# A change to a kernel

A Trainium2 kernel in raw Bass. Each change is traced through the code before it is run; then its result is given, and at the end why.

## The inputs

From the reference program:

~~~python
kernel_name = 'mk_decoder_preln_d1_seqx_r8_5bf762'
~~~

The reference program's inputs, by name, type and shape:

~~~text
x: float32 [32, 128, 128]
ctx_1024: float32 [32, 128, 128]
fside_Bx16xSxS2_0: float32 [32, 16, 128, 128]
fside_SxS2_0: float32 [128, 128]
mask_BxS2_bf0: bool [32, 128]
L0_attn_Wq: float32 [128, 128]
L0_attn_Wk: float32 [128, 128]
L0_attn_Wv: float32 [128, 128]
L0_attn_Wf: float32 [128, 256]
L0_attn_g_norm_w: float32 [32]
L0_attn_Wo: float32 [128, 128]
L0_xattn_Wq: float32 [128, 128]
L0_xattn_bq: float32 [128]
L0_xattn_Wk: float32 [128, 128]
L0_xattn_bk: float32 [128]
L0_xattn_Wv: float32 [128, 128]
L0_xattn_bv: float32 [128]
L0_xattn_Wo: float32 [128, 128]
L0_xattn_bo: float32 [128]
L0_ffn_wi: float32 [512, 128]
L0_ffn_bi: float32 [512]
L0_ffn_wo: float32 [128, 512]
L0_ffn_bo: float32 [128]
L0_ffn_lora_A: float32 [8, 16, 128]
L0_ffn_lora_B: float32 [8, 512, 16]
L0_ffn_gate_w: float32 [8, 128]
L0_ffn_gate_b: float32 [8]
~~~

## The kernel

This version passes the check below. Parts that the changes do not touch are left out, as marked.

~~~python
import concourse.bass as bass
from concourse import mybir
from contextlib import ExitStack
B, T, D = 32, 128, 128
GH, GK, GM = 4, 32, 64
XH, XD = 16, 8
XG = 4
NI = XH // XG
F, E, R = 512, 8, 16
FC = F // 128
PAIRS = B // 2
GROUP = 4
# ... lines 13 to 16 left out
def need(engine, semaphore, count):
    if isinstance(count, int) and count <= 0:
        return
    engine.wait_ge(semaphore, count)
# ... lines 21 to 27 left out
def decoder(nc, x, ctx_in, fside, amask, kmask, g_wq, g_wk, g_wv, g_wf, g_norm, g_wo,
            x_wq, x_bq, x_wk, x_bk, x_wv, x_bv, x_wo, x_bo,
            wi, bi, wo, bo, lora_a, lora_b, gate_w, gate_b, out):
    fp32, fp32r, u8 = mybir.dt.float32, mybir.dt.float32r, mybir.dt.uint8
    ALU, ACT, AX = mybir.AluOpType, mybir.ActivationFunctionType, mybir.AxisListType
    stack = ExitStack()
    with stack:
        def sb(name, shape, dt=fp32):
            return stack.enter_context(nc.sbuf_tensor(name, shape, dt))
        def sem(name):
            return stack.enter_context(nc.semaphore(name))
        X = sb("X", [128, B, D])
        ident = sb("ident", [128, 128])
        ones = sb("ones", [128, 128])
        minus_half = sb("minus_half", [128, 16])
        eps_tile = sb("eps_tile", [128, 16])
        stats = sb("stats", [128, GROUP, 6])
        meanvar = sb("meanvar", [128, GROUP, 2])
        vareps = sb("vareps", [128, GROUP])
        rstd = sb("rstd", [128, GROUP])
        g_wqkf = sb("g_wqkf", [128, 512])
        g_wv_sb = sb("g_wv_sb", [128, 128])
        g_wo_raw = sb("g_wo_raw", [128, 128])
        g_wo_sb = sb("g_wo_sb", [128, 128])
        g_norm_col = sb("g_norm_col", [128, 1])
        mask_a = sb("mask_a", [128, 128])
        mask_b = sb("mask_b", [128, 128])
        tri_centred = sb("tri_centred", [128, 128])
        head_mask = sb("head_mask", [128, 2])
        neg_mean = sb("neg_mean", [128, GROUP])
        lower = sb("lower", [128, GROUP])
# ... lines 59 to 70 stand in the diff
        half_mask = sb("half_mask", [128, 128])
        amask_sb = sb("amask_sb", [128, 128])
        kmask_sb = sb("kmask_sb", [128, B * 128], u8)
        la_raw = sb("la_raw", [128, 128])
        gw_raw = sb("gw_raw", [E, 128])
        woT = sb("woT", [128, FC, 128])
        laT = sb("laT", [128, 128])
        gwT = sb("gwT", [128, E])
        bi_col = sb("bi_col", [128, FC])
        neg_bi = sb("neg_bi", [128, FC])
        fbo_row = sb("fbo_row", [1, 128])
        twos = sb("twos", [1, 128])
        f_bias = sb("f_bias", [128, 128])
        gb_sb = sb("gb_sb", [128, E])
        before = sb("before", [128, E, E])
        P = sb("c_P", [128, 2, XH, 128])
        spare = P[:].rearrange("p q (n c) t -> p (q n) c t", c=FC)
        x_w_raw, wi_raw, lb_raw, wo_raw, bi_wide = (spare[:, k, :, :] for k in range(5))
        HIGH, LOW = 0, 1
        PASSES = ((HIGH, HIGH), (HIGH, LOW), (LOW, HIGH))
        NT = GROUP * 128
        xs = sb("xs", [128, 2, 2, NT], fp32r)
# ... lines 93 to 99 stand in the diff
            n = 1
            for k in shape[1:]:
                n *= k
            part = shared[:, at[0]:at[0] + n]
            at[0] += n
            assert at[0] <= SHARED
            names = "abcde"[:len(shape) - 1]
            if len(names) == 1:
                return part
            return part.rearrange(f"p ({' '.join(names)}) -> p {' '.join(names)}", **dict(zip(names, shape[1:])))
        banks = stack.enter_context(nc.psum_tensor("banks", [128, 8, 512], fp32))
        s_x = [sem(f"x_loaded{i}") for i in range(4)]
        s_gw = sem("slot_weights_loaded")
        s_xw = sem("cross_weights_loaded")
        s_fw = sem("expert_weights_loaded")
        s_km = sem("key_mask_loaded")
        s_ident = sem("identity_made")
        s_masks = sem("slot_masks_made")
        s_const = sem("constants_made")
        s_passed = sem("waits_passed")
        s_cstep = sem("constant_step")
        s_wT = sem("weights_transposed")
        s_wcopy = sem("transposed_weights_copied")
        s_dconst = sem("vector_constants_made")
        x_d = x.rearrange("b t d -> t b d")
        out_d = out.rearrange("b t d -> t b d")
        XC = B // 4
        def bank(i):
            return banks[:, i, :]
        def setup_sync(sp):
            sp.dma_start(X[:, 0:XC, :], x_d[:, 0:XC, :]).then_inc(s_x[0], 16)
            for src, lo in ((g_wq, 0), (g_wk, 128), (g_wf, 256)):
                sp.dma_start(g_wqkf[:, lo:lo + src.shape[1]], src).then_inc(s_gw, 16)
            sp.dma_start(g_wv_sb[:], g_wv).then_inc(s_gw, 16)
            sp.dma_start(g_wo_raw[:], g_wo).then_inc(s_gw, 16)
            for h in range(GH):
# ... lines 136 to 144 stand in the diff
            for c in range(FC):
                sp.dma_start(lb_raw[:, c, :].rearrange("p (e r) -> p e r", r=R),
                             lora_b[:, c * 128:(c + 1) * 128, :].rearrange("e p r -> p e r")).then_inc(s_fw, 16)
            sp.dma_start(la_raw[:], lora_a.rearrange("e r d -> (e r) d")).then_inc(s_fw, 16)
            sp.dma_start(gw_raw[:], gate_w).then_inc(s_fw, 16)
            for c in range(FC):
                sp.dma_start(bi_col[:, c:c + 1], bi[c * 128:(c + 1) * 128, None]).then_inc(s_fw, 16)
            sp.dma_start(fbo_row[:], bo[None, :]).then_inc(s_fw, 16)
            sp.dma_start(gb_sb[:], gate_b[None, :].broadcast_to([128, E])).then_inc(s_fw, 16)
            for c in range(1, 4):
                sp.dma_start(X[:, c * XC:(c + 1) * XC, :], x_d[:, c * XC:(c + 1) * XC, :]).then_inc(s_x[c], 16)
            sp.dma_start(kmask_sb[:], kmask.rearrange("b s -> (b s)")[None, :].broadcast_to([128, B * 128])).then_inc(s_km, 16)
        GW, XW, FW = 16 * 9, 16 * 9, 16 * (2 + FC + 2 + FC + 2)
        pool_steps = [0]
        def pool_step(pool, ins):
            pool_steps[0] += 1
            ins.then_inc(s_cstep, 1)
            pool.wait_ge(s_cstep, pool_steps[0])
        def fill(pool, *tiles):
            for tile, value in tiles:
                pool_step(pool, nc.gpsimd.memset(tile[:], value))
        def keep(pool, m, op, base, pattern, per_partition, other=0.0):
            pool_step(pool, nc.gpsimd.affine_select(out=m[:], in_=m[:], compare_op=op, fill=other, base=base,
                                                    pattern=pattern, channel_multiplier=per_partition))
        def in_block(pool, m, heads, width):
            keep(pool, m, ALU.is_ge, 0, [[-width, heads]], 1)
            keep(pool, m, ALU.is_ge, width - 1, [[width, heads]], -1)
# ... lines 172 to 175 left out
        def setup_slot_masks(pool):
            fill(pool, (tri_centred, 1.0 / GATE_DIV), (head_mask, 1.0), (mask_a, -float(GK) ** -0.5), (mask_b, -1.0))
            for m in (tri_centred, mask_a, mask_b):
                keep(pool, m, ALU.is_ge, 0, [[1, 128]], -1)
            pool_step(pool, nc.gpsimd.tensor_scalar(tri_centred[0:T // 2, :], tri_centred[0:T // 2, :], -1.0 / GATE_DIV, None,
                                                    ALU.add))
            for g in range(2):
                rows = head_mask[64 * g:64 * g + 64, :]
                keep(pool, rows, ALU.is_ge, 0, [[-GK, 2]], 1)
                keep(pool, rows, ALU.is_ge, GK - 1, [[GK, 2]], -1)
            pool.sem_inc(s_masks, 1)
        def setup_constants(pool):
            fill(pool, (ones, 1.0), (twos, 2.0), (vp, 0.0), (in_head, 1.0), (before, 1.0))
            keep(pool, before, ALU.is_gt, 0, [[1, E], [-1, E]], 0)
            in_block(pool, in_head, XH, XD)
            pool.sem_inc(s_const, 1)
        def turn_weights(pieces):
            for place, weight, unit in pieces:
                last = nc.tensor.transpose(place, weight, unit)
            last.then_inc(s_wT, 1)
        def setup_tensor_0(pe):
            pe.wait_ge(s_xw, XW)
            turn_weights((bank(6)[:, 128 * i:128 * i + 128], x_w_raw[:, i, :], ident[:]) for i in range(4))
        def setup_tensor_1(pe):
            pe.wait_ge(s_fw, FW)
            turn_weights((bank(7)[:, 128 * c:128 * c + 128], wi_raw[:, c, :], ident[:]) for c in range(FC))
            pe.wait_ge(s_wcopy, 1)
            turn_weights((bank(6)[:, 128 * c:128 * c + 128], wo_raw[:, c, :], ident[:]) for c in range(FC))
            turn_weights((bank(4)[:, 128 * c:128 * c + 128], lb_raw[:, c, :], ident[:]) for c in range(FC))
            turn_weights(((bank(5)[:, 0:128], la_raw[:], ident[:]), (bank(5)[:, 128:128 + E], gw_raw[:], ident[0:E, 0:E])))
        def setup_tensor_2(pe):
            pe.wait_ge(s_const, 1)
# ... lines 208 to 220 stand in the diff
            act.wait_ge(s_wT, 3)
            nc.scalar.copy(woT[:].rearrange("p i d -> p (i d)"), bank(6)).then_inc(s_wcopy, 1)
            act.wait_ge(s_wT, 4)
            nc.scalar.copy(lb_s[:, HIGH, :], bank(4)).then_inc(s_wcopy, 1)
            act.wait_ge(s_wT, 5)
            nc.scalar.copy(laT[:], bank(5)[:, 0:128])
            nc.scalar.copy(gwT[:], bank(5)[:, 128:128 + E]).then_inc(s_wcopy, 1)
        def setup_scalar_2(act):
            act.wait_ge(s_wT, 6)
            nc.scalar.copy(x_bias[:], bank(6)[:, 0:128])
            nc.scalar.copy(f_bias[:], bank(6)[:, 128:256]).then_inc(s_wcopy, 1)
        def setup_vector(dve):
            dve.wait_ge(s_const, 1)
            dve.wait_ge(s_gw, GW)
            nc.vector.tensor_scalar(g_wo_sb[:], g_wo_raw[:], g_norm_col[:], float(GK) ** 0.5, ALU.mult,
                                    ALU.mult).then_inc(s_dconst, 1)
# ... lines 237 to 243 stand in the diff
            for c in range(FC):
                last = nc.vector.tensor_scalar(bi_wide[:, c, :], ones[:], bi_col[:, c:c + 1], None, ALU.mult)
            last.then_inc(s_dconst, 1)
            dve.wait_ge(s_wcopy, 2)
            nc.vector.tensor_tensor(wi_s[:, LOW, :], bank(7), wi_s[:, HIGH, :], ALU.subtract).then_inc(s_dconst, 1)
            dve.wait_ge(s_wcopy, 4)
            nc.vector.tensor_tensor(lb_s[:, LOW, :], bank(4), lb_s[:, HIGH, :], ALU.subtract).then_inc(s_dconst, 1)
        xn = carve([128, 2, 128])
        xT = carve([128, 2, 2, 128])
        qkT = carve([128, 2, 2, 2, 128])
        qbd = carve([128, 2, 2, 2, 128])
        Ep = carve([128, 2, 2, 256])
        sp_ = carve([128, 2, 2, 256])
        spT = carve([128, 2, 2, 2, 128])
        vS = carve([128, 2, 2, 128])
        Am = carve([128, 2 * GH, 128])
        lg = carve([128, 2 * GH, GM])
        mx = carve([128, 2 * GH])
        rs = carve([128, 2, 2 * GH])
        pp = carve([128, 2, 256])
        ppT = carve([128, 2, 2, 2, 128])
        Bm = carve([128, 2 * GH, 128])
        un = carve([128, 2, 256])
        sq = carve([128, 256])
        ss = carve([128, 2 * GH])
        rt = carve([128, 2 * GH])
        rr = carve([128, 2 * GH])
        ss2 = carve([128, 2 * GH])
        on = carve([128, 2 * GH, GK])
# ... lines 273 to 278 left out
        G = {n: sem("g_" + n) for n in (
            "stats", "aggr", "vareps", "rstd", "lower", "neg", "xn", "xTp", "xT", "z", "abs", "exp1", "ln", "ls", "sig", "dec",
# ... lines 281 to 283 left out
        def bc(ap, n):
            return ap[:, None, :].broadcast_to([128, n, ap.shape[1]])
        def inner(ap, n):
            return ap[:, :, None].broadcast_to([128, ap.shape[1], n])
        def gsa_tensor(pe, t, par, gate, turn, intra, mix, finish, ahead, weigh=None):
            def x_turned():
                need(pe, G["xn"], t + 1)
                need(pe, G["sT"], t - 1)
                need(pe, G["onT"], t - 3)
                for b in range(2):
                    last = nc.tensor.transpose(bank(2)[:, 128 * b:128 * b + 128], xn[:, b, :], ident[:])
# ... lines 295 to 327 left out
            def attention():
# ... lines 329 to 331 left out
                for b in range(2):
                    for g in range(2):
                        rows = slice(64 * g, 64 * g + 64)
                        last = nc.tensor.matmul(bank(4 + g)[:, 256 * b:256 * b + 256], qkT[rows, q, 1, b, :],
                                                qbd[rows, q, b, :, :].rearrange("p h t -> p (h t)"), start=True, stop=True)
# ... lines 337 to 354 left out
            def slot_mix():
# ... lines 356 to 359 left out
                for b in range(2):
                    for c in range(2):
                        for half in range(2):
                            rows, i = slice(64 * half, 64 * half + 64), 2 * b + c
                            last = nc.tensor.matmul(bank(6 + half)[:, 128 * i:128 * i + 128], spT[rows, q, b, c, :],
                                                    ppT[rows, q, b, c, :], start=True, stop=True)
# ... lines 366 to 411 left out
        def gsa_normalise(act, p):
            need(act, G["neg"], p + 1)
            need(act, G["xTp"], p)
            for b in range(2):
                last = nc.scalar.activation(xn[:, b, :], X[:, 2 * p + b, :] if isinstance(p, int) else
                                            X[:, bass.ds(2 * p + b, 1), :].rearrange("p a d -> p (a d)"),
                                            ACT.Identity, bias=neg_mean[:, b:b + 1], scale=rstd[:, b:b + 1])
            last.then_inc(G["xn"], 1)
        def gsa_scalar(act, t, par, gate, turn, intra, mix, finish, ahead, weigh=None):
            def x_turned():
                need(act, G["xTp"], t + 1)
                need(act, G["vp"], t - 1)
                nc.scalar.copy(xT[:, par, :, :], bank(2)[:, 0:256].rearrange("p (b t) -> p b t", b=2)).then_inc(G["xT"], 1)
# ... lines 425 to 428 left out
            def exps():
                need(act, G["abs"], t + 1)
                nc.scalar.activation(wk[:], wk[:], ACT.Exp, scale=-1.0).then_inc(G["exp1"], 1)
            def logs():
                need(act, G["exp1"], t + 1)
                nc.scalar.activation(wk[:], wk[:], ACT.Ln, bias=1.0).then_inc(G["ln"], 1)
# ... lines 435 to 439 left out
            def decays():
# ... lines 441 to 443 left out
                nc.scalar.activation(dec[:].rearrange("p b m -> p (b m)"), LS[:, 1, :], ACT.Exp, scale=1.0 / GATE_DIV).then_inc(G["dec"], 1)
            def decay_exps():
# ... lines 446 to 451 left out
                nc.scalar.activation(csum, csum, ACT.Exp, scale=-1.0).then_inc(G["eminus"], 1)
            def values():
# ... lines 454 to 456 left out
                nc.scalar.copy(vS[:, q, :, :], bank(3)[:, 0:256].rearrange("p (b v) -> p b v", b=2)).then_inc(G["v"], 1)
            def s_turned():
# ... lines 459 to 461 left out
                nc.scalar.copy(spT[:, q, :, :, :].rearrange("p b c t -> p (b c t)"), bank(2)).then_inc(G["sT"], 1)
# ... lines 463 to 465 left out
            def weights_turned():
# ... lines 467 to 469 left out
                nc.scalar.copy(ppT[:, q, :, :, :].rearrange("p b c t -> p (b c t)"), bank(7)).then_inc(G["ppT"], 1)
            def outputs():
# ... lines 472 to 474 left out
                nc.scalar.copy(un[:, q, :], bank(6)[:, 0:256]).then_inc(G["un"], 1)
            def outputs_turned():
# ... lines 477 to 479 left out
                nc.scalar.copy(onT[:].rearrange("p b t -> p (b t)"), bank(2)[:, 0:256]).then_inc(G["onT"], 1)
# ... lines 481 to 508 left out
        def gsa_stats(dve, p):
            need(dve, G["aggr"], 2 * p)
            for b in range(2):
                nc.vector.bn_stats(stats[:, b, :], X[:, 2 * p + b, :]).then_inc(G["stats"], 1)
            need(dve, G["neg"], p)
            hold(dve, G["stats"], 2 * p + 2, s_passed)
            for b in range(2):
                nc.vector.bn_aggr(meanvar[:, b, :], stats[:, b, :]).then_inc(G["aggr"], 1)
        def gsa_vector(dve, t, par, gate, turn, intra, mix, finish, ahead, sums=None, squares=None):
# ... lines 518 to 525 left out
            def silu():
# ... lines 527 to 529 left out
                nc.vector.tensor_tensor(qkT[:, q, :, :, :].rearrange("p w b t -> p (w b t)"), bank(0), sg[:],
                                        ALU.mult).then_inc(G["silu"], 1)
            def slots():
# ... lines 533 to 536 left out
                nc.vector.scalar_tensor_tensor(sp_[:, q, :, :].rearrange("p b m -> p (b m)"),
                                               dec[:].rearrange("p b m -> p (b m)"), 1.0, bank(3),
                                               ALU.subtract, ALU.mult).then_inc(G["s"], 1)
            def causal_attention():
# ... lines 541 to 543 left out
                nc.vector.tensor_tensor(Am[:], banks[:, 4:6, :].rearrange("p a (h t) -> p (a h) t", t=128),
                                        bc(mask_a[:], 2 * GH), ALU.mult).then_inc(G["am"], 1)
            def slot_logits():
# ... lines 547 to 549 left out
                nc.vector.tensor_tensor(lgp, lgp, Ep[:, q, :, :].rearrange("p b (h m) -> p (b h) m", m=GM), ALU.mult).then_inc(G["lgts"], 1)
            def slot_maxima():
# ... lines 552 to 557 left out
                nc.vector.tensor_tensor(lg[:], lgp, inner(mx[:], GM), ALU.subtract).then_inc(G["shift"], 1)
# ... lines 559 to 562 left out
            def causal_mix():
# ... lines 564 to 566 left out
                nc.vector.tensor_tensor(Bm[:], banks[:, 6:8, :].rearrange("p a (h t) -> p (a h) t", t=128),
                                        bc(mask_b[:], 2 * GH), ALU.mult).then_inc(G["bm"], 1)
# ... lines 569 to 601 left out
        def gsa_rstd(pool, p):
            need(pool, G["aggr"], 2 * (p + 1))
            need(pool, G["rstd"], p)
            need(pool, G["neg"], p)
            nc.gpsimd.tensor_tensor(lower[:, 0:2], meanvar[:, 0:2, 0], minus_one[:, 0:2], ALU.mult).then_inc(G["lower"], 1)
            nc.gpsimd.tensor_tensor(vareps[:, 0:2], meanvar[:, 0:2, 1], eps_tile[:, 0:2], ALU.add).then_inc(G["vareps"], 1)
            need(pool, G["lower"], p + 1)
            need(pool, G["vareps"], p + 1)
            need(pool, G["xn"], p)
            nc.gpsimd.tensor_tensor(rstd[:, 0:2], vareps[:, 0:2], minus_half[:, 0:2], ALU.pow).then_inc(G["rstd"], 1)
            need(pool, G["rstd"], p + 1)
            nc.gpsimd.tensor_tensor(neg_mean[:, 0:2], lower[:, 0:2], rstd[:, 0:2], ALU.mult).then_inc(G["neg"], 1)
        def gsa_pool(pool, t, par, gate, turn, intra, mix, finish, ahead, norms=None):
            def heads_apart():
# ... lines 616 to 620 left out
                nc.gpsimd.tensor_tensor(qbd[:, q, :, :, :], queries, heads, ALU.mult).then_inc(G["qbd"], 1)
            def squares():
# ... lines 623 to 625 left out
                nc.gpsimd.tensor_tensor(sq[:], un[:, q, :], un[:, q, :], ALU.mult).then_inc(G["sq"], 1)
            def floors():
# ... lines 628 to 630 left out
                nc.gpsimd.tensor_tensor(rt[:], rs[:, q, :], rs[:, q, :], ALU.mult).then_inc(G["rt"], 1)
                need(pool, G["rt"], p + 1)
                nc.gpsimd.tensor_tensor(rt[:], rt[:], slot_eps[:, 0:2 * GH], ALU.mult).then_inc(G["rt1"], 1)
# ... lines 634 to 642 left out
            def outputs_normalised():
# ... lines 644 to 646 left out
                nc.gpsimd.tensor_tensor(on[:], un[:, q, :].rearrange("p (h v) -> p h v", v=GK), inner(rr[:], GK),
                                        ALU.mult).then_inc(G["on"], 1)
            def slot_weights():
                p, q = t - 2, par
                need(pool, G["p"], p + 1)
                need(pool, G["ppTp"], p)
                nc.gpsimd.tensor_tensor(pp[:].rearrange("p b m -> p (b m)"), lg[:].rearrange("p h m -> p (h m)"),
                                        Ep[:, q, :, :].rearrange("p b m -> p (b m)"), ALU.mult).then_inc(G["pp"], 1)
            def roots_ahead():
                gsa_rstd(pool, t + 1)
            if ahead:
                roots_ahead()
            if turn:
                heads_apart()
            if intra:
                slot_weights()
            if mix:
                squares()
            if mix if norms is None else norms:
                floors()
                root()
                outputs_normalised()
        def gsa_peeled(tick, t):
            tick(t, t % 2, *(0 <= t - k < PAIRS for k in (0, 1, 2, 3, 4, -1)))
        def gsa_loop(engine, tick):
            with engine.Fori(6, PAIRS - 2, 2) as t:
                tick(t, 0, True, True, True, True, True, True)
                tick(t + 1, 1, True, True, True, True, True, True)
        ctxb = sb("c_ctx", [128, 2, 128])
        fs = sb("c_fside", [128, 2, XH, 128])
# ... lines 677 to 685 stand in the diff
        rsx = sb("c_sum", [128, 2, XH])
        rc = sb("c_recip", [128, XH])
# ... lines 688 to 699 stand in the diff
        SCORE_BANKS = (1, 4, 5, 6)
        FIRST_BANKS = (0, 1, 5, 4)
        def first_batches(n):
            return isinstance(n, int) and n < 2
        def score_bank(n, i):
            return bank((FIRST_BANKS if first_batches(n) else SCORE_BANKS)[i])
        def x_masks(dve, k):
            need(dve, C["fm"], k)
            km = kmask_sb[:, bass.ds(k * T, T)]
            nc.vector.scalar_tensor_tensor(cm[:], km, -3.0e38, half_mask[:], ALU.mult, ALU.add).then_inc(C["cm"], 1)
        def x_biases(pool, k, m, q):
            need(pool, C["cm"], k + 1)
            need(pool, s_fs[q], 32 * (m + 1))
            need(pool, C["tt"], 4 * k - 4)
            nc.gpsimd.tensor_tensor(fm[:, q, :, :], fs[:, q, :, :], bc(cm[:], XH), ALU.add).then_inc(C["fm"], 1)
        def x_tensor(pe, m, q, norm, project, scores, attend, finish):
# ... lines 716 to 729 stand in the diff
                need(pe, s_ctx[q], 16 * (m + 2))
                need(pe, C["x2"], n - 1)
                need(pe, C["v"], n + 1)
                if first_batches(n + 1):
                    need(pe, C["tt"], 4 * n + 5)
                nc.tensor.transpose(bank(0)[:, 0:128], xn2[:], ident[:])
                nc.tensor.transpose(bank(0)[:, 128:256], ctxb[:, q, :], ident[:]).then_inc(C["Tp"], 1)
            def reciprocals_turned():
                need(pe, C["rx"], n)
                need(pe, C["oT"], n - 1)
# ... lines 740 to 750 stand in the diff
                if finish:
# ... lines 752 to 758 stand in the diff
                if i == 1:
                    need(pe, C["ptA"], n)
                else:
                    need(pe, C["ptD"], 3 * n + max(0, i - 1))
                for j in range(XG):
                    last = nc.tensor.transpose(bank(2 + i % 2)[:, 128 * j:128 * j + 128], P[:, q, XG * i + j, :], ident[:])
                last.then_inc(C["pt"], 1)
            def mix_values():
                need(pe, C["ptD"], 3 * n)
                need(pe, C["ptA"], n)
                need(pe, C["RT"], n)
                need(pe, C["v"], n)
                for j in range(XG):
                    for i in range(NI):
                        last = nc.tensor.matmul(bank(7)[32 * i:32 * i + 32, 0:128],
                                                vp[:, o, VPAD * i + 32 * j:VPAD * i + 32 * j + 32],
                                                PTs[:, o, i, 128 * j:128 * j + 128], start=(j == 0), stop=(j == XG - 1))
                last.then_inc(C["pv"], 1)
            if scores:
                all_scores()
            if project:
                inputs_turned()
            if finish:
                reciprocals_turned()
            if attend:
                weights_turned(0)
                weights_turned(1)
            if project:
                queries_keys()
            if finish:
                mix_values()
            if attend:
                weights_turned(2)
            if scores or finish:
                outputs_values()
            if attend:
                weights_turned(3)
        def x_scalar(act, m, q, norm, project, scores, attend, finish):
            n = 2 * m + q
            o = 1 - q
            def exps(batch, par, i):
                need(act, C["tt"], 4 * batch + i + 1)
                for h in range(XG * i, XG * i + XG):
                    last = nc.scalar.activation(P[:, par, h, :], P[:, par, h, :], ACT.Exp, bias=mn[:, par, h:h + 1], scale=-1.0,
                                                accum_out=rsx[:, par, h:h + 1])
                last.then_inc(C["ex"], 1)
# ... lines 805 to 819 stand in the diff
                nc.scalar.copy(RT[:], bank(7)[:, 0:128]).then_inc(C["RT"], 1)
            def weights_turned():
                need(act, C["pt"], 4 * n + 4)
                need(act, C["pv"], n - 1)
                nc.scalar.copy(PTs[:, q, 3, :], bank(3)).then_inc(C["ptA"], 1)
            if attend:
                exps(n, q, 1)
            if project:
                inputs_turned()
            if finish:
                reciprocals_turned()
            if attend:
                exps(n, q, 2)
            if project:
                queries_keys()
            if attend:
                exps(n, q, 3)
            if scores:
                exps(n + 1, o, 0)
            if attend:
                weights_turned()
        def x_row(m, q, k):
            n = 2 * m + q + k
            return X[:, n, :] if isinstance(n, int) else X[:, bass.ds(n, 1), :].rearrange("p a d -> p (a d)")
        def x_vector(dve, m, q, norm, project, scores, attend, finish):
            n = 2 * m + q
            o = 1 - q
            def score(i):
                need(dve, C["fm"], n + 2)
                need(dve, C["pt"], 4 * n - 3 + i)
                hold(dve, C["sc"], 4 * n + i + 5, s_passed)
                for j in range(XG):
                    h = XG * i + j
                    last = nc.vector.tensor_tensor_reduce(out=P[:, o, h, :], in0=score_bank(n + 1, i)[:, 128 * j:128 * j + 128],
                                                          in1=fm[:, o, h, :], scale=-2.0, scalar=3.0e38, op0=ALU.add,
                                                          op1=ALU.min, accum_out=mn[:, o, h:h + 1])
                last.then_inc(C["tt"], 1)
            def statistics():
                need(dve, C["xn"], n + 3)
                need(dve, C["aggr"], n + 3)
                nc.vector.bn_stats(stats[:, 0, :], x_row(m, q, 3)).then_inc(C["stats"], 1)
            def aggregates():
                need(dve, C["vareps"], n + 3)
                hold(dve, C["stats"], n + 4, s_passed)
                nc.vector.bn_aggr(meanvar[:, 0, :], stats[:, 0, :]).then_inc(C["aggr"], 1)
            def normalise():
                need(dve, C["rstd"], n + 4)
                need(dve, C["Tp"], n + 3)
                nc.vector.tensor_scalar(xn2[:], x_row(m, q, 3), meanvar[:, 0, 0:1], rstd[:, 0:1],
                                        ALU.subtract, ALU.mult).then_inc(C["xn"], 1)
            def outputs():
                need(dve, C["pv"], n)
                need(dve, C["yv"], n + 1)
                nc.vector.tensor_tensor(oTs[:], bank(7)[:, 0:128], RT[:], ALU.mult).then_inc(C["oT"], 1)
# ... lines 874 to 880 left out
            def reciprocals_spread():
                need(dve, C["rc"], n + 1)
                need(dve, C["Rp"], n)
                nc.vector.tensor_copy(rx[:], inner(rc[:], XD)).then_inc(C["rx"], 1)
            def add_to_stream():
                need(dve, C["yv"], n + 2)
                need(dve, C["xbias"], n)
                nc.vector.tensor_tensor(x_row(m, q, -1), bank(0)[:, 0:128], x_row(m, q, -1), ALU.add).then_inc(C["x2"], 1)
            def values():
                need(dve, C["yv"], n + 2)
                need(dve, C["pv"], n)
                dst = vp[:, o, :].rearrange("p (i j w) -> p i j w", i=NI, j=XG)[:, :, :, 0:XD]
                nc.vector.tensor_copy(dst, bank(0)[:, 128:256].rearrange("p (i j d) -> p i j d", i=NI, j=XG)).then_inc(C["v"], 1)
# ... lines 894 to 906 left out
            if scores:
                score(2)
            if finish:
                outputs()
            if scores:
                score(3)
            if attend:
                weights_turned(2)
            if scores:
                values()
            if finish:
                add_to_stream()
            if attend:
                reciprocals()
                reciprocals_spread()
            if norm:
                normalise()
        def x_pool(pool, m, q, norm, project, scores, attend, finish):
            n = 2 * m + q
            def output_bias():
                need(pool, C["xn"], n + 3)
                nc.gpsimd.tensor_tensor(x_row(m, q, 2), x_row(m, q, 2), x_bias[:], ALU.add).then_inc(C["xbias"], 1)
            def roots():
                need(pool, C["aggr"], n + 4)
                need(pool, C["rstd"], n + 3)
                nc.gpsimd.tensor_tensor(vareps[:, 0:1], meanvar[:, 0, 1:2], eps_tile[:, 0:1], ALU.add).then_inc(C["vareps"], 1)
                need(pool, C["vareps"], n + 4)
# ... lines 934 to 942 stand in the diff
                if project:
                    keys_apart()
                    output_bias()
                return
            if project:
                output_bias()
                x_biases(pool, n + 2, m + 1, q)
                keys_apart()
            if norm:
                roots()
        def x_peeled(step, n):
            step(n // 2, n % 2, *(0 <= n + k < B for k in (3, 2, 1, 0, -1)))
        def x_loop(engine, step):
            with engine.Fori(1, B // 2 - 2, 1) as m:
                step(m, 0, True, True, True, True, True)
                step(m, 1, True, True, True, True, True)
        def x_loads(sp):
            def load(m, q):
                n = 2 * m + q
                need(sp, C["Tp"], n - 1)
                sp.dma_start(ctxb[:, q, :], ctx_in[bass.ds(n, 1)].rearrange("o s d -> (o s) d")).then_inc(s_ctx[q], 16)
                need(sp, C["fm"], n - 1)
                bias = fside[bass.ds(n, 1)].rearrange("o h t s -> (o t) h s")
                for half in range(2):
                    rows = slice(64 * half, 64 * half + 64)
                    sp.dma_start(fs[rows, q, :, :], bias[rows, :, :]).then_inc(s_fs[q], 16)
            load(0, 0)
            load(0, 1)
            with sp.Fori(1, B // 2, 1) as m:
                load(m, 0)
                load(m, 1)
        at[0] = 0
# ... lines 975 to 995 left out
        M = {n: sem("f_" + n) for n in (
            "stats", "aggr", "vareps", "rstd", "xn", "Tp", "xT", "lg", "up", "uT", "l0", "mx", "sh", "ex", "fl", "gt", "eq",
            "eq2", "sum", "rank", "top", "et", "num", "den", "rden", "vs", "hot1", "hot", "hp", "um", "i1", "r1", "i2", "h",
            "y", "out", "bias", "added",
            "x_high", "x_low", "u_high", "u_low")}
        s_out = [sem(f"stored{i}") for i in range(2)]
        def f_tensor(pe, m, q, norm, route, expert):
            t = 2 * m + q
            def x_turned():
                need(pe, M["xn"], t + 1)
# ... lines 1006 to 1008 left out
                last.then_inc(M["Tp"], 1)
# ... lines 1010 to 1071 left out
        def f_scalar(act, m, q, norm, route, expert):
            t = 2 * m + q
            p = t - 1
            def relu(c):
                need(act, M["i1"], FC * p + c + 1)
                need(act, M["h"], FC * (p - 1) + c + 1)
                nc.scalar.activation(r1[:, c, :], bank(2 + c % 2), ACT.Relu, bias=bi_col[:, c:c + 1]).then_inc(M["r1"], 1)
            def x_turned():
                need(act, M["Tp"], t + 1)
                need(act, M["x_low"], t - 1)
                nc.scalar.copy(xT3[:, q, :], bank(1)).then_inc(M["xT"], 1)
            def x_high():
                need(act, M["xT"], t + 1)
                need(act, M["i1"], FC * (t - 1))
                nc.scalar.copy(xs[:, q, HIGH, :], xT3[:, q, :]).then_inc(M["x_high"], 1)
            def lora_inner():
                need(act, M["up"], t + 1)
                need(act, M["u_low"], t)
                nc.scalar.copy(uT[:], bank(1)).then_inc(M["uT"], 1)
                need(act, M["uT"], t + 1)
                need(act, M["um"], t)
                nc.scalar.copy(us[:, HIGH, :], uT[:]).then_inc(M["u_high"], 1)
# ... lines 1094 to 1111 left out
        def f_vector(dve, m, q, norm, route, expert):
# ... lines 1113 to 1120 left out
            def statistics():
                need(dve, M["aggr"], GROUP * (t + 1))
                src = x3(1)
                for b in range(GROUP):
                    nc.vector.bn_stats(stats[:, b, :], src[:, b, :]).then_inc(M["stats"], 1)
                need(dve, M["vareps"], t + 1)
                hold(dve, M["stats"], GROUP * (t + 2), s_passed)
                for b in range(GROUP):
                    nc.vector.bn_aggr(meanvar[:, b, :], stats[:, b, :]).then_inc(M["aggr"], 1)
            def normalise():
                need(dve, M["rstd"], t + 2)
                need(dve, M["Tp"], t + 1)
                src = x3(1)
                for b in range(GROUP):
                    last = nc.vector.tensor_scalar(xn3[:, b, :], src[:, b, :], meanvar[:, b, 0:1], rstd[:, b:b + 1],
                                                   ALU.subtract, ALU.mult)
                last.then_inc(M["xn"], 1)
            def logits():
                need(dve, M["lg"], t + 1)
                step(nc.vector.tensor_tensor(lgt[:], bank(4)[:, 0:GROUP * E].rearrange("p (b e) -> p b e", e=E),
                                             bc(gb_sb[:], GROUP), ALU.add), "l0")
                step(nc.vector.tensor_reduce(rmx[:], lgt[:], AX.X, ALU.max), "mx")
                step(nc.vector.tensor_tensor(lgt[:], lgt[:], inner(rmx[:], E), ALU.subtract), "sh")
            def ranks():
# ... lines 1145 to 1152 left out
                step(nc.vector.tensor_tensor(tf, tf, flat, ALU.mult), "eq2")
# ... lines 1154 to 1156 left out
            def choices():
                need(dve, M["rank"], t + 1)
                need(dve, M["hp"], t)
                wide = inner(rank[:], R)
# ... lines 1161 to 1164 left out
            def gates():
                step(nc.vector.tensor_scalar(top[:], rank[:], 2.0, None, ALU.is_lt), "top")
                step(nc.vector.tensor_tensor(top[:], top[:], ex[:].rearrange("p b e -> p (b e)"), ALU.mult), "et")
# ... lines 1168 to 1172 left out
                need(dve, M["bias"], t - 1)
                nc.vector.tensor_tensor(vs[:, q, :], num[:], rden[:], ALU.mult).then_inc(M["vs"], 1)
            def chosen_inner():
# ... lines 1176 to 1178 left out
                for w in range(2):
                    for part in (HIGH, LOW):
                        last = nc.vector.tensor_tensor(um[:, q, w, part, :], bank(5 + w), us[:, part, :], ALU.mult)
# ... lines 1182 to 1187 left out
            def add_to_stream():
# ... lines 1189 to 1192 left out
                for b in range(GROUP):
                    last = nc.vector.scalar_tensor_tensor(y3[:, o, b, :], bank(7)[:, 128 * b:128 * b + 128], vs[:, o, b:b + 1],
                                                          old[:, b, :], ALU.mult, ALU.add)
# ... lines 1196 to 1218 left out
        def f_pool(pool, m, q, norm, route, expert):
            t = 2 * m + q
            def roots():
                need(pool, M["aggr"], GROUP * (t + 2))
                need(pool, M["rstd"], t + 1)
                nc.gpsimd.tensor_tensor(vareps[:], meanvar[:, :, 1], eps_tile[:, 0:GROUP], ALU.add).then_inc(M["vareps"], 1)
                need(pool, M["vareps"], t + 2)
                need(pool, M["xn"], t + 1)
                nc.gpsimd.tensor_tensor(rstd[:], vareps[:], minus_half[:, 0:GROUP], ALU.pow).then_inc(M["rstd"], 1)
# ... lines 1228 to 1233 left out
            def output_bias():
                need(pool, M["vs"], t + 1)
                need(pool, M["added"], t)
                nc.gpsimd.tensor_tensor(gated_bias[:], bc(f_bias[:], GROUP), inner(vs[:, q, :], 128), ALU.mult).then_inc(M["bias"], 1)
                need(pool, M["bias"], t + 1)
# ... lines 1239 to 1253 left out
        def f_stores(sp):
            for q in range(2):
                sp.sem_inc(s_out[q], 16)
            with sp.Fori(0, GROUPS // 2, 1) as m:
                for q in range(2):
                    g = 2 * m + q
                    sp.wait_ge(M["out"], g + 1)
                    sp.dma_start(out_d[:, bass.ds(GROUP * g, GROUP), :], y3[:, q, :, :]).then_inc(s_out[q], 16)
            for q in range(2):
                sp.wait_ge(s_out[q], 16 * (GROUPS // 2 + 1))
        blk = stack.enter_context(nc.Block())
        @blk.sync
        def _(sp):
            setup_sync(sp)
            x_loads(sp)
            f_stores(sp)
        @blk.gpsimd
        def _(pool):
# ... lines 1272 to 1286 left out
            pool.wait_ge(G["xn"], PAIRS)
            x_peeled(cross, -3)
            gsa_peeled(gsa, PAIRS)
            pool.wait_ge(s_xw, XW)
            pool.wait_ge(s_wcopy, 6)
# ... lines 1292 to 1305 left out
            pool.wait_ge(C["xn"], B)
# ... lines 1307 to 1316 left out
        def _(act):
# ... lines 1318 to 1335 left out
            act.wait_ge(s_xw, XW)
# ... lines 1337 to 1362 left out
        def _(dve):
# ... lines 1364 to 1385 left out
            dve.wait_ge(G["xn"], PAIRS)
# ... lines 1387 to 1402 left out
            dve.wait_ge(C["xn"], B)
# ... lines 1404 to 1415 left out
        def _(pe):
# ... lines 1417 to 1426 left out
            pe.wait_ge(s_wcopy, 5)
# ... lines 1428 to 1430 left out
            pe.wait_ge(s_wcopy, 6)
# ... lines 1432 to 1475 left out
def kernel(**inputs):
# ... lines 1477 to 1486 left out
    out = nc.dram_tensor("out_dram", (B, T, D), _mybir.dt.float32, kind="ExternalOutput").ap()
# ... lines 1488 to 1490 left out
~~~

## The check

Each version is built for the chip and then run in the instruction-level simulator with its race detector on. The run must end, and the outputs must be finite and agree with the reference within bounds. A version can fail by a data race, a semaphore race, a deadlock, NaN or inf, wrong values, a read of memory that it has not written, or a refusal by the build. The simulator fills memory that was never written with NaN and refuses most reads of bytes that still belong to an earlier tile. The race detector takes semaphore waits and drains, with what follows from them, as order. Queue order serves between TensorE's matmuls and transposes, except in the row-tile case below; on another engine it does not order a compute instruction's write after an earlier compute instruction's read, whatever the distance. It also counts as data races, when nothing orders them, two engines on one PSUM bank and 32-partition quadrant, reads included; two matmuls from different row tiles of one tiling mode into one bank and quadrant; and two Pool instructions in which different Q7 cores both read or both write the same 16 partitions, the cores being counted from each operand's start partition. A wait on an engine's compute instruction covers its earlier compute instructions. Most reads of SBUF or PSUM bytes last written under another tensor's name are refused, padding included.

## Change 1, to the kernel above

~~~diff
--- before.py
+++ after.py
@@ -59,12 +59,10 @@
         minus_one = sb("minus_one", [128, 16])
         slot_eps = sb("slot_eps", [128, 16])
         x_wT = sb("x_wT", [128, 4, 128])
-        bq_raw = sb("bq_raw", [128, 1])
-        bq_col = sb("bq_col", [128, 1])
-        bk_col = sb("bk_col", [128, 1])
+        bias_rows = sb("bias_rows", [128, 128])
+        bq_row, bk_row, bo_row = (bias_rows[32 * i:32 * i + 1, :] for i in range(3))
         bv_col = sb("bv_col", [128, 1])
         bv_wide = sb("bv_wide", [128, 128])
-        bo_row = sb("bo_row", [1, 128])
         x_bias = sb("x_bias", [128, 128])
         in_head = sb("in_head", [128, XH])
         k_mask = sb("k_mask", [128, XG])
@@ -93,7 +91,7 @@
         um = sb("um", [128, 2, 2, 2, NT], fp32r)
         wi_s = sb("wi_s", [128, 2, F], fp32r)
         lb_s = sb("lb_s", [128, 2, F], fp32r)
-        SHARED = 20736
+        SHARED = 18432
         shared = sb("shared", [128, SHARED])
         at = [0]
         def carve(shape):
@@ -136,9 +134,9 @@
                 sp.dma_start(g_norm_col[GK * h:GK * h + GK, :], g_norm[:, None]).then_inc(s_gw, 16)
             for i, w in enumerate((x_wq, x_wk, x_wv, x_wo)):
                 sp.dma_start(x_w_raw[:, i, :], w).then_inc(s_xw, 16)
-            for dst, src in ((bq_raw, x_bq), (bk_col, x_bk), (bv_col, x_bv)):
-                sp.dma_start(dst[:], src[:, None]).then_inc(s_xw, 16)
-            sp.dma_start(bo_row[:], x_bo[None, :]).then_inc(s_xw, 16)
+            for dst, src in ((bq_row, x_bq), (bk_row, x_bk), (bo_row, x_bo)):
+                sp.dma_start(dst, src[None, :]).then_inc(s_xw, 16)
+            sp.dma_start(bv_col[:], x_bv[:, None]).then_inc(s_xw, 16)
             sp.dma_start(amask_sb[:], amask).then_inc(s_xw, 16)
             sp.dma_start(wi_raw, wi.rearrange("(c p) d -> p c d", p=128)).then_inc(s_fw, 16)
             sp.dma_start(wo_raw, wo.rearrange("d (c f) -> d c f", c=FC)).then_inc(s_fw, 16)
@@ -208,13 +206,14 @@
             pe.wait_ge(s_wcopy, 3)
             pe.wait_ge(s_dconst, 3)
             nc.tensor.matmul(bank(6)[:, 0:128], bv_wide[:], x_wT[:, 3, :], start=True, stop=False)
-            nc.tensor.matmul(bank(6)[:, 0:128], ones[0:1, :], bo_row[:], start=False, stop=True)
+            nc.tensor.matmul(bank(6)[:, 0:128], ones[64:65, :], bo_row, start=False, stop=True)
             for c in range(FC):
                 nc.tensor.matmul(bank(6)[:, 128:256], bi_wide[:, c, :], woT[:, c, :], start=(c == 0), stop=False)
             nc.tensor.matmul(bank(6)[:, 128:256], twos[:], fbo_row[:], start=False, stop=True).then_inc(s_wT, 1)
         def setup_scalar_0(act):
             act.wait_ge(s_wT, 1)
-            nc.scalar.copy(x_wT[:].rearrange("p i d -> p (i d)"), bank(6)).then_inc(s_wcopy, 1)
+            nc.scalar.activation(x_wT[:, 0, :], bank(6)[:, 0:128], ACT.Copy, scale=0.5 * float(XD) ** -0.5)
+            nc.scalar.copy(x_wT[:, 1:4, :].rearrange("p i d -> p (i d)"), bank(6)[:, 128:512]).then_inc(s_wcopy, 1)
         def setup_scalar_1(act):
             act.wait_ge(s_wT, 2)
             nc.scalar.copy(wi_s[:, HIGH, :], bank(7)).then_inc(s_wcopy, 1)
@@ -237,7 +236,7 @@
             dve.wait_ge(s_xw, XW)
             nc.vector.tensor_reduce(k_mask[:], in_head[:].rearrange("p (i j) -> p j i", j=XG), AX.X, ALU.add)
             nc.vector.tensor_scalar(half_mask[:], amask_sb[:], 0.5, None, ALU.mult)
-            nc.vector.tensor_scalar(bq_col[:], bq_raw[:], 0.5 * float(XD) ** -0.5, None, ALU.mult)
+            nc.vector.tensor_scalar(bq_row, bq_row, 0.5 * float(XD) ** -0.5, None, ALU.mult)
             nc.vector.tensor_scalar(bv_wide[:], ones[:], bv_col[:], None, ALU.mult).then_inc(s_dconst, 1)
             dve.wait_ge(s_fw, FW)
             nc.vector.tensor_scalar(neg_bi[:], bi_col[:], -1.0, None, ALU.mult)
@@ -677,9 +676,8 @@
         fm = sb("c_bias", [128, 2, XH, 128])
         cm = sb("c_cm", [128, 128])
         xn2 = sb("c_xn", [128, 128])
-        cT = sb("c_cT", [128, 2, 128])
-        qx = sb("c_q", [128, 2, 128])
-        kx = sb("c_k", [128, 128])
+        xcT = sb("c_xcT", [128, 2, 2, 128])
+        qk = sb("c_qk", [128, 2, 2, 128])
         VPAD = XG * (32 + XD)
         vp = sb("c_vpad", [128, 2, NI * VPAD])
         mn = sb("c_min", [128, 2, XH])
@@ -688,12 +686,11 @@
         at[0] = late
         kbd = carve([128, 2, XG, 128])
         PTs = carve([128, 2, NI, 512])
-        xT2 = carve([128, 128])
         rx = carve([128, XH, XD])
         RT = carve([128, 128])
         oTs = carve([128, 128])
         C = {n: sem("c_" + n) for n in (
-            "stats", "aggr", "vareps", "rstd", "xn", "xbias", "Tp", "T", "qkp", "q", "k", "kbd", "cm", "fm",
+            "stats", "aggr", "vareps", "rstd", "xn", "xbias", "Tp", "T", "qkp", "qk", "kbd", "cm", "fm",
             "sc", "tt", "ex", "rc", "rx", "Rp", "RT", "pt", "ptD", "ptA", "pv", "oT", "yv", "v", "x2")}
         s_ctx = [sem(f"c_ctx_loaded{i}") for i in range(2)]
         s_fs = [sem(f"c_fside_loaded{i}") for i in range(2)]
@@ -716,14 +713,14 @@
             n = 2 * m + q
             o = 1 - q
             def all_scores():
-                need(pe, C["q"], n + 2)
+                need(pe, C["qk"], n + 2)
                 need(pe, C["kbd"], n + 2)
                 need(pe, C["tt"], 4 * n + 4)
                 if first_batches(n + 1):
                     need(pe, C["v"], n + 1)
                 for i in range(NI):
                     rows = slice(32 * i, 32 * i + 32)
-                    nc.tensor.matmul(score_bank(n + 1, i), qx[rows, o, :], kbd[rows, o, :, :].rearrange("p j s -> p (j s)"),
+                    nc.tensor.matmul(score_bank(n + 1, i), qk[rows, o, 0, :], kbd[rows, o, :, :].rearrange("p j s -> p (j s)"),
                                      start=True, stop=True).then_inc(C["sc"], 1)
             def inputs_turned():
                 need(pe, C["xn"], n + 3)
@@ -740,11 +737,14 @@
                 nc.tensor.transpose(bank(7)[:, 0:128], rx[:].rearrange("p h d -> p (h d)"), ident[:]).then_inc(C["Rp"], 1)
             def queries_keys():
                 need(pe, C["T"], n + 3)
-                nc.tensor.matmul(bank(0)[:, 0:128], x_wT[:, 0, :], xT2[:], start=True, stop=True)
-                nc.tensor.matmul(bank(0)[:, 128:256], x_wT[:, 1, :], cT[:, q, :], start=True, stop=True).then_inc(C["qkp"], 1)
+                for w, row in ((0, bq_row), (1, bk_row)):
+                    place = bank(0)[:, 128 * w:128 * w + 128]
+                    nc.tensor.matmul(place, row, ones[32 * w:32 * w + 1, :], start=True, stop=False)
+                    last = nc.tensor.matmul(place, x_wT[:, w, :], xcT[:, q, w, :], start=False, stop=True)
+                last.then_inc(C["qkp"], 1)
             def outputs_values():
                 if project:
-                    need(pe, C["k"], n + 3)
+                    need(pe, C["qk"], n + 3)
                 else:
                     need(pe, C["x2"], n - 1)
                     need(pe, C["v"], min(n + 1, B))
@@ -752,7 +752,7 @@
                     need(pe, C["oT"], n)
                     last = nc.tensor.matmul(bank(0)[:, 0:128], oTs[:], x_wT[:, 3, :], start=True, stop=True)
                 if scores:
-                    last = nc.tensor.matmul(bank(0)[:, 128:256], cT[:, o, :], x_wT[:, 2, :], start=True, stop=True)
+                    last = nc.tensor.matmul(bank(0)[:, 128:256], xcT[:, o, 1, :], x_wT[:, 2, :], start=True, stop=True)
                 last.then_inc(C["yv"], 1)
             def weights_turned(i):
                 need(pe, C["ex"], 4 * n + i + 1)
@@ -805,15 +805,12 @@
             def inputs_turned():
                 need(act, C["Tp"], n + 3)
                 need(act, C["yv"], n + 1)
-                nc.scalar.copy(xT2[:], bank(0)[:, 0:128])
-                nc.scalar.copy(cT[:, q, :], bank(0)[:, 128:256]).then_inc(C["T"], 1)
+                nc.scalar.copy(xcT[:, q, :, :].rearrange("p w t -> p (w t)"), bank(0)[:, 0:256]).then_inc(C["T"], 1)
             def queries_keys():
                 need(act, C["qkp"], n + 3)
                 need(act, C["sc"], 4 * n + 4)
-                nc.scalar.activation(qx[:, q, :], bank(0)[:, 0:128], ACT.Identity, bias=bq_col[:],
-                                     scale=0.5 * float(XD) ** -0.5).then_inc(C["q"], 1)
-                need(act, C["kbd"], n + 2)
-                nc.scalar.activation(kx[:], bank(0)[:, 128:256], ACT.Identity, bias=bk_col[:]).then_inc(C["k"], 1)
+                need(act, C["kbd"], n + 1)
+                nc.scalar.copy(qk[:, q, :, :].rearrange("p w t -> p (w t)"), bank(0)[:, 0:256]).then_inc(C["qk"], 1)
             def reciprocals_turned():
                 need(act, C["Rp"], n)
                 need(act, C["oT"], n - 1)
@@ -934,9 +931,9 @@
                 need(pool, C["xn"], n + 3)
                 nc.gpsimd.tensor_tensor(rstd[:, 0:1], vareps[:, 0:1], minus_half[:, 0:1], ALU.pow).then_inc(C["rstd"], 1)
             def keys_apart():
-                need(pool, C["k"], n + 3)
+                need(pool, C["qk"], n + 3)
                 need(pool, C["sc"], 4 * n + 4)
-                nc.gpsimd.tensor_tensor(kbd[:, q, :, :], bc(kx[:], XG), inner(k_mask[:], 128), ALU.mult).then_inc(C["kbd"], 1)
+                nc.gpsimd.tensor_tensor(kbd[:, q, :, :], bc(qk[:, q, 1, :], XG), inner(k_mask[:], 128), ALU.mult).then_inc(C["kbd"], 1)
             if isinstance(n, int) and n < 0:
                 if norm:
                     roots()
~~~

### Trace

1. Hunks in order.
- Names: `bq_raw`, `bq_col`, `bk_col` and `bo_row` go; `bias_rows` [128,128] arrives, with rows at partitions 0, 32 and 64.
- `SHARED` goes from 20736 to 18432 elements per partition.
- DMAs on `s_xw`: three row loads and `bv_col`.
- `setup_tensor_2`: the output-bias matmul uses `ones[64:65, :]` with `bo_row`, into bank 6.
- `setup_scalar_0`: `x_wT` is copied out of bank 6 in two parts, the first scaled.
- `setup_vector`: `bq_row` is scaled in place.
- Buffers: `cT`, `qx`, `kx` and `xT2` become `xcT` and `qk`, each [128,2,2,128]; semaphores `q` and `k` become `qk`.
- PE: `all_scores`, `queries_keys` and `outputs_values` get new operands and waits. ACT: one copy replaces two instructions, twice. Pool: `keys_apart` reads `qk[:, q, 1, :]`.

2. Does the `s_xw` total still hold? There are four weights, three rows, `bv_col` and `amask_sb`: 9 DMAs of 16, and `XW` = 16*9. Each row load moves [1,128] into [1,128]. Rows other than 0, 32 and 64 of `bias_rows` are never written, but every printed use slices one row, so no NaN row enters a matmul.

3. Is `bq_row` scaled before PE reads it? DVE waits `s_xw`, scales `bq_row`, then `bv_wide` increments `s_dconst` to 2 and `bi_wide` raises it to 3. `setup_tensor_2` has `pe.wait_ge(s_dconst, 3)`, which covers the earlier scaling. `pe.wait_ge(s_const, 1)` there covers `ones`, and PE waited `s_xw` in `setup_tensor_0` for `bk_row` and `bo_row`. The placing of `setup_tensor_2` against the first cross step is left out. `queries_keys` first runs at n=-2, since `project` is 0 <= n+2.

4. Are the values the same? Formerly q = s*(Wq x) + s*bq with s = 0.5*XD^-0.5. Now `x_wT[:, 0, :]` carries s and `bq_row` carries s. The K=1 product with lhsT `row` and rhs ones gives bias[m] at every token, so bias runs along output partitions as the ACT bias did. For the output bias, lhsT is ones and rhs is `bo_row`, bias along the free axis as before. Index 0 of `x_wT` has no other printed reader. The first part of the split copy has no increment, but the second part's increment covers it; 128 plus 384 columns make 512.

5. Does accumulation work in bank 0? For w=0 the bias matmul has `start=True` on columns 0:128, and the weight matmul adds with `start=False`. For w=1 `start=True` clears bits of the whole bank, as the Trainium skill's PSUM page states, but the w=0 group is already finished and its data stays. Columns 128:256 then take bias and add. Both groups are right.

6. Are the row operands legal? Starts are 0, 32 and 64, lhsT and rhs share each start, and K=1. `ones[32 * w:32 * w + 1, :]` gives partitions 0 and 32, matching the rows. All are fp32 SBUF into fp32 PSUM.

7. Do row tiles collide? The `bq_row` matmul sits in row tile 0 and the `bk_row` matmul in row tile 32, both 32-row mode, both into bank 0 over four quadrants. That pairing is the named hazard. Issue order is bq (row 0), `x_wT[:, 0, :]` (all 128 rows), bk (row 32), `x_wT[:, 1, :]` (all rows). The full-array matmul is of another tiling mode and uses the rows of both, so queue order holds from bq to it and from it to bk; the chain orders the pair. In `setup_tensor_2`, row 64 into bank 6 is followed by FC=4 full matmuls before `twos` in row 0. At n=-1, `all_scores` puts row tile 0 into `FIRST_BANKS[0]` = bank 0, after the row-32 matmul of n=-2, but it waits `qk` >= 1, which ACT gives after `qkp`. This closes if a full matmul between counts as order, which the queue rule of the check supports.

8. Slots of `qk`. Step n writes batch n+2 to slot q, last holding batch n. Readers of batch n: scores, done at `sc` = 4n+4, which is waited; `keys_apart` of batch n, done at `kbd` = n+1, which is waited. The looser count (n+2 before) fits the second slot. Trip n=-2: both counts are non-positive and skipped. Trip n=2, q=0: waits `sc` 12 and `kbd` 3, batch 2 finished. Last project n=29: batch 31, waits `sc` 120 and `kbd` 30. Scores of step n read slot o, batch n+1, after `qk` >= n+2.

9. Slots of `xcT`. Step n overwrites batch n in slot q. Its readers are the query and key matmuls of step n-2 and the value matmul of step n-1. `yv` starts at step -1 with 1, so step n-1 gives n+1, exactly the ACT wait `need(act, C["yv"], n + 1)`; the earlier query matmuls are covered by the same wait. The value matmul in step n reads `xcT[:, o, 1, :]`, batch n+1, written under `T` = n+2, waited by PE one step before. Part 0 is x and part 1 context, matching transposes at 0:128 and 128:256.

10. Bank 0 handover. PE waits `T` n+3 before `queries_keys`, so ACT's 256-column read is finished. ACT reads again after `qkp`; PE's next write waits `qk` n+3. DVE's `values` and `add_to_stream` wait `yv` n+2, which follows that. No two engines meet on the bank.

11. `keys_apart` waits `qk` n+3, and `sc` 4n+4 frees `kbd` slot q. Could the merge make a cycle? ACT waits for `kbd` of batch n only, which Pool made two steps before; Pool waits for ACT of this step; PE scores wait for both of batch n+1. Every edge goes back.

12. Space. Late carves fall from 5632 to 5504 elements; the sb tensors grow from 640 to 1024 for `xcT` and `qk`, 1536 bytes, while `shared` drops 9216 bytes. Total falls. Does `assert at[0] <= SHARED` hold? Printed GSA carves sum to 11576 elements; the other carves, `late`, and the f_ carves are left out, so the high-water mark cannot be formed. Nothing printed exceeds 18432.

13. Weighing: no fault shown. The riskiest new accesses are the bias rows in different row tiles of bank 0, closed by the full matmul `x_wT[:, w, :]` between them, and the unseen carve total is the remaining doubt. The forecast is that the version passes.

Verdict before the run: it passes the check (chance of passing: 79 in 100).

### Result

The version failed with a data race.

~~~text
PsumBankConflict: PSUM bank conflict (core 0): PE WRITE(banks) and the earlier PE WRITE(banks) both use PSUM bank 6, partitions 0-31, and nothing orders them: the earlier instruction is PE instruction #68 and engine PE is only synchronized with PE instructions through #56. PSUM collision: two Tensor Engine matmuls from different row tiles (stationary operands at SBUF partitions 64 and 0, tiling mode 32x128) write the same PSUM bank quadrant (partitions 0-127 and 0-127) without ordering. The PE array runs different row tiles of one tiling mode concurrently; on trn2 this is NRT error 1004 (PSUM_COLLISION) at 4 or more fp32 columns per matmul and silently wrong sums at 1-2 columns.
Prior Instruction I-3682 :  PE Matmult out=[dt.float32@banks_set+3072:[[4096, 128], [1, 128]]] in=[dt.float32@bias_rows_set+8192:[[128, 1], [1, 128]], dt.float32@ones_set+8192:[[128, 1], [1, 128]]] start_tensor_calc=False stop_tensor_calc=True tile_size=(32, 128) tile_position=(64, 0) 
Current Instruction I-3687 :  PE Matmult out=[dt.float32@banks_set+3200:[[4096, 128], [1, 128]]] in=[dt.float32@fbo_row_set:[[128, 1], [1, 128]], dt.float32@twos_set:[[128, 1], [1, 128]]] start_tensor_calc=False stop_tensor_calc=True tile_size=(32, 128) tile_position=(0, 0)  update:S[weights_transposed]++1
~~~

## Trying a fix

The message names two PE writes to bank 6. Instruction #68, tile position (64, 0), is the product of `ones[64:65, :]` and `bo_row` in `setup_tensor_2`; the current one, position (0, 0), is `twos[:]` with `fbo_row[:]`. Both are K=1 in mode 32x128. The `FC` full matmuls between them create no order, and PE is synchronized only through #56. The change set this off by placing `bo_row` at partition 64; it was at 0. `queries_keys` has the same slip in bank 0: `bq_row` at row 0, `bk_row` at row 32, only a full matmul between. A repair must give each pair one row tile or a completion wait. Laying the three rows side by side on partition 0 cures both places without new semaphores and keeps the biases in the matmuls.

~~~diff
--- before.py
+++ after.py
@@ -60,6 +60,6 @@
         slot_eps = sb("slot_eps", [128, 16])
         x_wT = sb("x_wT", [128, 4, 128])
-        bias_rows = sb("bias_rows", [128, 128])
-        bq_row, bk_row, bo_row = (bias_rows[32 * i:32 * i + 1, :] for i in range(3))
+        bias_rows = sb("bias_rows", [1, 3 * 128])
+        bq_row, bk_row, bo_row = (bias_rows[:, 128 * i:128 * i + 128] for i in range(3))
         bv_col = sb("bv_col", [128, 1])
         bv_wide = sb("bv_wide", [128, 128])
@@ -207,5 +207,5 @@
             pe.wait_ge(s_dconst, 3)
             nc.tensor.matmul(bank(6)[:, 0:128], bv_wide[:], x_wT[:, 3, :], start=True, stop=False)
-            nc.tensor.matmul(bank(6)[:, 0:128], ones[64:65, :], bo_row, start=False, stop=True)
+            nc.tensor.matmul(bank(6)[:, 0:128], ones[0:1, :], bo_row, start=False, stop=True)
             for c in range(FC):
                 nc.tensor.matmul(bank(6)[:, 128:256], bi_wide[:, c, :], woT[:, c, :], start=(c == 0), stop=False)
@@ -740,5 +740,5 @@
                 for w, row in ((0, bq_row), (1, bk_row)):
                     place = bank(0)[:, 128 * w:128 * w + 128]
-                    nc.tensor.matmul(place, row, ones[32 * w:32 * w + 1, :], start=True, stop=False)
+                    nc.tensor.matmul(place, row, ones[0:1, :], start=True, stop=False)
                     last = nc.tensor.matmul(place, x_wT[:, w, :], xcT[:, q, w, :], start=False, stop=True)
                 last.then_inc(C["qkp"], 1)
~~~

Every K=1 bias product now sits in row tile 0, as does the score matmul that the first batches put in bank 0, so neither printed pair crosses row tiles. `bias_rows` grows from 512 to 1536 bytes per partition, well inside the 9216 that `shared` gave up. The values and the `s_xw` total stay. The remaining risk is a later fault in the merged `qk` or `xcT` handovers, or in left-out placement; their printed counts recount correctly. Chance of passing: 88 in 100.

The patched version passed the check.

The run confirms that one row tile for the three bias rows clears the reported fault; the patched version was not run on a chip. This is a cure: the row-tile pair is gone and no wait is added. It gives up the rows at partitions 32 and 64 and takes 1024 more bytes per partition. The section above names one row tile or a completion wait as the only repairs; a drain between the two matmuls, or a separate bank for each, would also end the pair under the check's rule. No run reported the `queries_keys` pair or tested its edit alone, so that edit is not proven.

## Why change 1 failed

The deciding rule is printed in the check: queue order serves TensorE "except in the row-tile case below", and that case is two matmuls from different row tiles of one tiling mode into one bank and quadrant. Before the change `bo_row` shared the row tile of `twos`, and ACT added the query and key biases. Whether a chip would be harmed is unclear: the Trainium skill's PSUM page makes such collisions real, but its TensorE page has matmuls start and finish in program order.

The trace in hindsight. Step 7 found the reported pair, "row 64 into bank 6 is followed by FC=4 full matmuls before `twos` in row 0", and then dismissed it. It claimed that "queue order holds from bq to it and from it to bk; the chain orders the pair", and closed "if a full matmul between counts as order". The trace said that the queue rule of the check supports that condition, which it does not. The check takes waits and drains as order and takes queue order away across row tiles; it names no exemption for a matmul of another mode standing between. The lines from `ones[64:65, :]` to `twos[:]` hold no wait, which was visible before the run.

The same closing covered rows 0 and 32 in bank 0. Step 13 repeated the claim, as "closed by the full matmul". The patched version passed with the counts of steps 8 and 9 unchanged, and the sums printed in step 12 hold on recount.

To carry over. When a small-K matmul's operands move to another start partition, list every matmul of that tiling mode into the same bank and quadrant from another row tile, and look for a semaphore wait or a drain, or what follows from them, that orders each pair; under this check, full-array matmuls in between are not order.
